# Graph attention layer followed by a routed mixture-of-experts feed-forward block

A Trainium2 kernel in raw Bass, and a series of changes to it. Each change is traced through the code, then its result is given.

The kernel normalises 16 token tiles of 128 rows, projects them, and forms attention sums over an adjacency matrix; it then routes each token to an expert and runs that expert's feed-forward layer. Each engine has its own program in one block: SP and Pool issue the DMAs, Scalar casts and applies table functions, Vector does statistics and low-order halves, and PE transposes and multiplies. In the first stage, `pipeline` runs turns -2 to 16, and in a turn each engine works on tiles at fixed lags, with most buffers doubled by tile parity. Nothing orders the engines except explicit semaphores, whose thresholds are mostly counted from the tile number. Many fp32 operands are split into high and low 16-bit halves so that the matrix products keep precision.

## The inputs

The reference program's inputs, by name, type and shape:

~~~text
x: float32 [2048, 512]
adj: float32 [2048, 2048]
L0_gnn_W_seq: float32 [512, 512]
L0_gnn_a1: float32 [32]
L0_gnn_a2: float32 [32]
L0_gnn_W_out: float32 [512, 512]
L0_gnn_b_out: float32 [512]
L0_ffn_router_w: float32 [512, 4]
L0_ffn_w1: float32 [4, 512, 2048]
L0_ffn_b1: float32 [4, 2048]
L0_ffn_w2: float32 [4, 2048, 512]
L0_ffn_b2: float32 [4, 512]
~~~

## The kernel

This version passes the check below. Parts that the changes do not touch are left out, as marked.

~~~python
import concourse.bass as bass
from concourse import mybir
from contextlib import ExitStack
def gat_moe_kernel(nc, x, adj, w_seq, a1, a2, w_out, b_out, router_w, w1, b1, w2, b2, out):
    fp32, fp16, bf16, i32 = mybir.dt.float32, mybir.dt.float16, mybir.dt.bfloat16, mybir.dt.int32
    ALU = mybir.AluOpType
    ACT = mybir.ActivationFunctionType
    X = mybir.AxisListType.X
    ds = bass.ds
    P = 128
    N, D = x.shape
    DH = a1.shape[0]
    H = D // DH
    NT = N // P
    KC = D // P
    C = DH + 1
    BD = 2 * C
    Q = 3
    ALPHA = 0.2
    EPS = 1e-5
    SCALE = 256.0
    UNSCALE = 1.0 / (SCALE * SCALE)
    STEEP = 2.0 ** 100
    PAIRS = H // 2
    HALF = NT // 2
    SLOTS = 6
    RING = 4
    G_RING = 8
    COMB_BASE = 1
    BD_STEPS = 8
    LOGITS_AT = 5
    EXP_AT = LOGITS_AT + 9
    ONEHOT_AT = EXP_AT + 7
    ROUTE_STEPS = ONEHOT_AT + 18
    FUSED = (5, 13)
    FUSED_LAST = (3, 8, 13)
    MADE = NT - len(FUSED)
    G_BASE = 2 * NT
    E, F = b1.shape
    FC = F // P
    SLOT = 2 * P
    TT = SLOT // P
    SLOTS_MOE = (N + E * (SLOT - 1)) // SLOT
    CH = 2 * KC
    W = D + 2
    HSCALE = 64.0
    ctx = ExitStack()
    with ctx:
        at = [16512]
        def sb(name, shape, dt, offset=None):
            size = {fp32: 4, i32: 4, fp16: 2, bf16: 2}[dt]
            for n in shape[1:]:
                size *= n
            if offset is None:
                offset = at[0]
                at[0] += (size + 31) // 32 * 32
            return nc.alloc_sbuf_tensor_at(name, shape, dt, offset=offset)
# ... lines 58 to 113 left out
        at[0] = bd_region
        x_in = [sb(f"x_in{b}", [P, D], fp32) for b in range(2)]
        adj_in = [sb(f"adj_in{b}", [P, N], fp32) for b in range(2)]
        adj_b = [sb(f"adj_b{b}", [P, N], bf16) for b in range(2)]
        xs = [sb(f"xs{b}", [P, D], fp32) for b in range(2)]
        x_hl = [sb(f"x_hl{b}", [P, 2, D], fp16) for b in range(2)]
# ... lines 120 to 123 left out
        rstd = [sb(f"rstd{b}", [P, 1], fp32) for b in range(2)]
        degree = [sb(f"degree{b}", [P, 1], fp32) for b in range(2)]
        alone = [sb(f"alone{b}", [P, 1], fp32) for b in range(2)]
        wf = sb("wf", [P, KC, D], fp32)
# ... lines 128 to 211 left out
        psum = ctx.enter_context(nc.psum_tensor("psum", [P, 8, 512], fp32))
# ... lines 213 to 215 left out
        sorted_x = nc.dram_tensor("sorted_x", [SLOTS_MOE * SLOT, W], fp32, kind="Internal").ap()
        x1_dram = nc.dram_tensor("x1_dram", [N, D], fp32, kind="Internal").ap()
        s1_dram = nc.dram_tensor("s1_dram", [H, N], fp32, kind="Internal").ap()
        def sem(name):
            return ctx.enter_context(nc.semaphore(name))
        passed = sem("passed")
        consts, consts0 = sem("consts"), sem("consts0")
        x_loaded = [sem(f"x_loaded{b}") for b in range(2)]
        adj_loaded = [sem(f"adj_loaded{b}") for b in range(2)]
        wq_loaded, wo_loaded, a_loaded, bo_loaded = sem("wq_loaded"), sem("wo_loaded"), sem("a_loaded"), sem("bo_loaded")
        wprod_done = sem("wprod_done")
# ... lines 227 to 230 left out
        hi_done, lo_done, xtr_done, xT_done = (sem(n) for n in ("hi_done", "lo_done", "xtr_done", "xT_done"))
        cast_done, alone_done, amax_done, atr_done, adjT_a, adjT_v = (sem(n) for n in ("cast_done", "alone_done", "amax_done", "atr_done", "adjT_a", "adjT_v"))
        proj_done, s_done, vals_done, s_copied = (sem(n) for n in ("proj_done", "s_done", "vals_done", "s_copied"))
        factors, top_mm, factors_act = sem("factors"), sem("top_mm"), sem("factors_act")
# ... lines 235 to 260 left out
        def at_least(eng, s, n):
            if not isinstance(n, int) or n > 0:
                eng.wait_ge(s, n)
        def wait_apart(eng, s, n):
            eng.wait_ge(s, n)
            eng.sem_inc(passed, 1)
        def chain(eng, s, ins, n):
            ins.then_inc(s, 1)
            eng.wait_ge(s, n)
        def chain_apart(eng, s, ins, n):
            ins.then_inc(s, 1)
            wait_apart(eng, s, n)
        x_t = x.rearrange("(t p) d -> p t d", p=P)
        adj_t = adj.rearrange("(t p) n -> p t n", p=P)
        x1_t = x1_dram.rearrange("(t p) d -> p t d", p=P)
        sorted_x_t = sorted_x.rearrange("(s p) d -> p s d", p=P)
        def pipeline(eng, first, steady, ebbing, end, body):
            def turn(i, b, k):
                def tile(lag):
                    if isinstance(i, int):
                        t = i + lag
                        return (t, t % 2, t // 2) if 0 <= t < NT else None
                    return i + lag, (b + lag) % 2, k + (b + lag) // 2
                return tile
            for i in range(first, steady):
                body(i, turn(i, i % 2, i // 2))
            with eng.Fori(steady // 2, ebbing // 2) as k:
                for b in range(2):
                    body(None, turn(2 * k + b, b, k))
            for i in range(ebbing, end):
                body(i, turn(i, i % 2, i // 2))
        FIRST_STAGE = (-2, 4, NT - 2, NT + 1)
        LAST_STAGE = (-1, KC + 2, NT - 2, NT + 5)
        def slot_loop(eng, body):
            body(0, 0, 0, True)
            body(1, 1, 0, True)
            with eng.Fori(1, SLOTS_MOE // 2) as k:
                body(2 * k, 0, k, True)
                body(2 * k + 1, 1, k, True)
            assert SLOTS_MOE % 2
            body(SLOTS_MOE - 1, 0, SLOTS_MOE // 2, False)
        def multiply_weights(eng, i):
            return eng.tensor_tensor(wprod[i].rearrange("p c (h d) -> p (c h) d", d=DH), wf[:, :, :].rearrange("p c (h d) -> p (c h) d", d=DH),
                                     aw[:, i:i + 1, :].to_broadcast([P, KC * H, DH]), ALU.mult)
        def make_bd(eng, made, work, h, slot, n):
            v = vals[:, :, ds(h * DH, DH)]
            fb = fac_b[:, :, ds(h, 1)]
            fd = fac_d[:, :, ds(h, 1)]
            dst = bd[:, ds(slot * (NT * Q * BD), NT * Q * BD)].rearrange("p (t q c) -> p t q c", t=NT, q=Q)
            eng.tensor_tensor(work[:, :, 0:DH], v, fb.to_broadcast([P, NT, DH]), ALU.mult).then_inc(made, 1)
            eng.tensor_tensor(work[:, :, C:C + DH], v, fd.to_broadcast([P, NT, DH]), ALU.mult).then_inc(made, 1)
            eng.tensor_copy(work[:, :, DH:C], fb).then_inc(made, 1)
            chain_apart(eng, made, eng.tensor_copy(work[:, :, C + DH:BD], fd), n + 4)
            chain_apart(eng, made, eng.tensor_copy(dst[:, :, 0, :], work[:, :, :]), n + 5)
            chain_apart(eng, made, eng.tensor_tensor(work[:, :, :], work[:, :, :], dst[:, :, 0, :], ALU.subtract), n + 6)
            chain_apart(eng, made, eng.tensor_copy(dst[:, :, 1, :], work[:, :, :]), n + 7)
            chain_apart(eng, made, eng.tensor_tensor(dst[:, :, 2, :], work[:, :, :], dst[:, :, 1, :], ALU.subtract), n + 8)
        block = ctx.enter_context(nc.Block())
        @block.sync
        def _(sp):
            def load_tile(t, b):
                at_least(sp, xs_done, t - 1)
                sp.dma_start(x_in[b][:, :], x_t[:, ds(t, 1), :]).then_inc(x_loaded[b], 16)
                at_least(sp, cast_done, t - 1)
                sp.dma_start(adj_in[b][:, :], adj_t[:, ds(t, 1), :]).then_inc(adj_loaded[b], 16)
            load_tile(0, 0)
            sp.dma_start(wf[:, :, :], w_seq.rearrange("(c p) n -> p c n", p=P)).then_inc(wq_loaded, 16)
            sp.dma_start(aw[:, 0, :], a1.partition_broadcast(P)).then_inc(a_loaded, 16)
            sp.dma_start(aw[:, 1, :], a2.partition_broadcast(P)).then_inc(a_loaded, 16)
            load_tile(1, 1)
            sp.dma_start(rw[:, :, :], router_w.rearrange("(c p) e -> p c e", p=P)).then_inc(rw_loaded, 16)
            with sp.Fori(1, NT // 2) as k:
                t = 2 * k
                load_tile(t, 0)
                load_tile(t + 1, 1)
            sp.wait_ge(s_copied, 3 * NT)
            sp.dma_start(s1_dram, s_row[0:H, :]).then_inc(s1_stored, 16)
            sp.wait_ge(s1_stored, 16)
            def load_row(h, b):
                at_least(sp, step_ready, 2 * MADE * (h - 1))
                if not isinstance(h, int):
                    sp.wait_ge(g_ready, G_BASE + 2 * NT * (h - 1))
                sp.dma_start(s1row[b][:, :], s1_dram[ds(h, 1), :].partition_broadcast(P)).then_inc(s1_loaded[b], 16)
            sp.wait_ge(factors, 9)
            load_row(0, 0)
            load_row(1, 1)
            with sp.Fori(1, H // 2) as k:
                h = 2 * k
                load_row(h, 0)
                load_row(h + 1, 1)
            sp.wait_ge(g_used, G_RING + 4 * NT * (PAIRS - 1))
            sp.dma_start(wo_f[:, :, :], w_out.rearrange("(c p) n -> p c n", p=P)).then_inc(wo_loaded, 16)
            sp.dma_start(bo_bc[:, :], b_out.partition_broadcast(P)).then_inc(bo_loaded, 16)
            sp.wait_ge(comb_done, COMB_BASE + 2 * H)
            def load_chunk(t, e, c):
                g = CH * t + c
                at_least(sp, w_hi_done, g - 1)
                at_least(sp, w_lo_done, g - 1)
                if c < KC:
                    src = w1[ds(e, 1), c * P:(c + 1) * P, :].rearrange("a p f -> p (a f)")
                    dst = stage[g % 2][:, :]
                else:
                    r = (c - KC) * (F // KC)
                    src = w2[ds(e, 1), r:r + F // KC, :].rearrange("a (q p) d -> p (a q) d", p=P)
                    dst = stage[g % 2][:, :].rearrange("p (q d) -> p q d", d=D)
                sp.dma_start(dst, src).then_inc(stage_loaded[g % 2], 16)
            sp.wait_ge(wlo_done, 3)
            sp.wait_ge(cleared, 16)
            for t in range(2):
                sp.dma_start(px[t][:, :], x_t[:, t, :]).then_inc(px_loaded[t], 16)
            for c in range(3):
                load_chunk(0, 0, c)
            for t in range(2, NT):
                sp.wait_ge(x1_done, t - 1)
                sp.dma_start(px[t % 2][:, :], x_t[:, t, :]).then_inc(px_loaded[t % 2], 16)
                if t + 1 < KC + 2:
                    load_chunk(0, 0, t + 1)
# ... lines 378 to 399 left out
        def _(pool):
# ... lines 401 to 424 left out
            COMB_STEPS = 4
# ... lines 426 to 444 left out
            def pair(p, prepare):
                if prepare:
                    wait_apart(pool, g_used, G_RING + 4 * NT * p)
                for hh in range(2):
                    for half in range(2):
                        if prepare and hh == 0:
                            h = 2 * p + 4 + half
                            make_bd(pool, bd_chain, bdf, h, h % SLOTS, (h - 2) * BD_STEPS)
                        combine(2 * p + hh, half, half, p % 2, hh, 4 * p + 2 * hh + half)
# ... lines 454 to 466 left out
                                       rden[b][:, :].rearrange("p (h a) -> p h a", a=1).to_broadcast([P, H, DH]), ALU.mult).then_inc(hn_done, 1)
                if tile(-4):
                    t, b, k = tile(-4)
                    wait_apart(pool, x1_done, t + 1)
                    pool.tensor_copy(x1[:, ds(t, 1), :].rearrange("p a d -> p (a d)"), x1_now[b][:, :]).then_inc(x1_kept, 1)
            pipeline(pool, *LAST_STAGE, last_stage)
            pool.wait_ge(cleared, 16)
            pool.wait_ge(route, ROUTE_STEPS)
            for t in range(NT):
                pool.wait_ge(xn_done, t + 1)
                pool.indirect_dma_start(out=sorted_x, out_offset=bass.IndirectOffsetOnAxis(ap=row_of[:, t:t + 1], axis=0),
                                        in_=xn[:, t, :], in_offset=None).then_inc(scattered, 16)
            pool.wait_ge(scattered, 16 * NT)
            pool.wait_ge(x1_stored, 16 * NT)
            def load_slot(t, b):
                if not isinstance(t, int):
                    wait_apart(pool, xg_lo_done, t - 1)
                else:
                    at_least(pool, xg_lo_done, t - 1)
                pool.dma_start(xg[b][:, :, :], sorted_x_t[:, ds(t * TT, TT), :]).then_inc(xg_loaded[b], 16)
            def slot(t, b, k, ahead):
                if ahead:
                    load_slot(t + 1, 1 - b)
                for tt in range(TT):
                    wait_apart(pool, row_done, TT * t + tt + 1)
                    pool.indirect_dma_start(out=out, out_offset=bass.IndirectOffsetOnAxis(ap=to_token[b][:, tt:tt + 1], axis=0),
                                            in_=y_sb[tt][:, :], in_offset=None).then_inc(out_stored[tt], 16)
                    if tt == 0 and ahead:
                        load_x1(t + 1, 1 - b)
            def load_x1(t, b):
                wait_apart(pool, tokens_known, t + 1)
                for tt in range(TT):
                    pool.indirect_dma_start(out=x1g[b][:, tt, :], out_offset=None, in_=x1_dram,
                                            in_offset=bass.IndirectOffsetOnAxis(ap=from_token[b][:, tt:tt + 1], axis=0)).then_inc(x1g_loaded[b], 16)
            load_slot(0, 0)
            load_x1(0, 0)
            slot_loop(pool, slot)
            for tt in range(TT):
                pool.wait_ge(out_stored[tt], 16 * SLOTS_MOE)
        @block.scalar
        def _(act):
            act.wait_ge(consts0, 2)
            def first_stage(i, tile):
                if i == 0:
                    act.wait_ge(wprep, 4)
                    act.activation(wa_hi[:, :, :], wa[:, :, :], ACT.Copy, scale=SCALE).then_inc(whi_done, 1)
                if tile(1):
                    t, b, k = tile(1)
                    act.wait_ge(mv_done, t + 1)
                    act.activation(std[b][:, :], mv[b][:, 1:2], ACT.Sqrt, bias=eps_col[:, :],
                                   scale=1.0 / (SCALE * SCALE)).then_inc(std_done, 1)
                if tile(0):
                    t, b, k = tile(0)
                    act.wait_ge(atr_done, 2 * t + 1)
                    act.activation(adjT[:, 0:NT // 2, ds(t * P, P)],
                                   bank[4].bitcast(bf16).rearrange("p (j c) -> p j c", c=P), ACT.Copy).then_inc(adjT_a, 1)
                if tile(1):
                    t, b, k = tile(1)
                    act.wait_ge(xs_done, t + 1)
                    at_least(act, xtr_done, t - 1)
                    act.activation(x_hl[b][:, 0, :], xs[b][:, :], ACT.Copy).then_inc(hi_done, 1)
                if i == -1:
                    act.wait_ge(wq_loaded, 16)
                    act.activation(wq_hi[:, :, :], wf[:, :, :], ACT.Copy, scale=SCALE).then_inc(whi_done, 1)
                if tile(2):
                    t, b, k = tile(2)
                    act.wait_ge(adj_loaded[b], 16 * (k + 1))
                    at_least(act, atr_done, 2 * (t - 1))
                    at_least(act, alone_done, t - 1)
                    act.activation(adj_b[b][:, :], adj_in[b][:, :], ACT.Copy, accum_out=degree[b][:, :]).then_inc(cast_done, 1)
                if tile(-1):
                    t, b, k = tile(-1)
                    act.wait_ge(proj_done, t + 1)
                    act.activation(vals[:, ds(t, 1), :], bank[2 + b], ACT.Copy, scale=UNSCALE).then_inc(vals_done, 1)
            pipeline(act, *FIRST_STAGE, first_stage)
            act.wait_ge(factors, 8)
            act.activation(fac_b[:, :, :], sy[:, :, :], ACT.Exp).then_inc(factors_act, 1)
            act.activation(fac_d[:, :, :], sy[:, :, :], ACT.Exp, scale=ALPHA).then_inc(factors_act, 1)
            act.activation(fac_a[:, :, :], sa[:, :, :], ACT.Exp).then_inc(factors_act, 1)
            act.activation(fac_c[:, :, :], sc[:, :, :], ACT.Exp).then_inc(factors_act, 1)
            act.wait_ge(factors_act, 4)
            act.wait_ge(factors, 9)
            def pair(p, fused):
                made = 0
                for hh in range(2):
                    h = 2 * p + hh
                    act.activation(bias_now[hh][:, :], steep_bias[:, :, ds(h, 1)].rearrange("p t a -> p (t a)"), ACT.Copy).then_inc(bias_done, 1)
                    act.wait_ge(bias_done, h + 1)
                    act.wait_ge(s1_loaded[hh], 16 * (p + 1))
                    for half in range(2):
                        w = 2 * hh + half
                        for j in range(NT):
                            if j in fused:
                                continue
                            back = [(ww, jj) for ww in range(-1, w + 1) for jj in range(NT)
                                    if jj not in (fused if ww >= 0 else FUSED) and (ww, jj) < (w, j)][-RING]
                            act.wait_ge(g_ready, G_BASE + 4 * NT * p + back[0] * NT + back[1] + 1)
                            ins = act.activation(steps[made % RING][:, :], s1row[hh][:, half * (N // 2):(half + 1) * (N // 2)],
                                                 ACT.Relu, bias=bias_now[hh][:, j:j + 1], scale=STEEP)
                            ins.then_inc(step_ready, 1)
                            made += 1
            with act.Fori(0, PAIRS - 1) as p:
                pair(p, FUSED)
            pair(PAIRS - 1, FUSED_LAST)
            def chunk_hi(t, b, c, k):
                act.wait_ge(stage_loaded[c % 2], 16 * ((CH // 2) * t + c // 2 + 1))
                if c == 0:
                    at_least(act, down_mm, TT * (t - 1))
                dst = wbuf[b][0][:, c, :] if c < KC else wbuf[b][2][:, (c - KC) * KC:(c - KC + 1) * KC, :].rearrange("p q d -> p (q d)")
                act.activation(dst, stage[c % 2][:, :], ACT.Copy, scale=SCALE).then_inc(w_hi_done, 1)
            act.wait_ge(wo_loaded, 16)
            act.activation(wo_hi[:, :, :], wo_f[:, :, :], ACT.Copy, scale=SCALE).then_inc(whi_done, 1)
            def last_stage(i, tile):
                if i is not None and 2 <= i < KC + 2:
                    chunk_hi(0, 0, i - 2, 0)
                if i is not None and NT + 1 <= i < NT + 3:
                    chunk_hi(0, 0, i - (NT + 1) + KC, 0)
                if tile(-4):
                    t, b, k = tile(-4)
                    act.wait_ge(x1tr_done, t + 1)
                    at_least(act, logit_mm, t - 1)
                    act.activation(x1T[b][:, :, :].rearrange("p c q -> p (c q)"), bank[4 + b], ACT.Copy).then_inc(x1T_done, 1)
                if tile(0):
                    t, b, k = tile(0)
                    act.wait_ge(htr_done, t + 1)
                    at_least(act, out_mm, t - 1)
                    act.activation(hT[b][:, :, :, :].rearrange("p a b c -> p (a b c)"), bank[b].bitcast(fp16), ACT.Copy).then_inc(hT_done, 1)
                if tile(-2):
                    t, b, k = tile(-2)
# ... lines 596 to 601 left out
                if tile(1):
                    t, b, k = tile(1)
                    act.wait_ge(hn_done, t + 1)
                    at_least(act, htr_done, t - 1)
                    act.activation(h_hl[b][:, 0, :], hn[b][:, :], ACT.Copy, scale=SCALE).then_inc(h_hi_done, 1)
            pipeline(act, *LAST_STAGE, last_stage)
            act.wait_ge(mv2_done, NT)
# ... lines 609 to 613 left out
            def tokens_hi(t, b, k):
                act.wait_ge(xg_loaded[b], 16 * (k + 1))
                at_least(act, xgtr_done, TT * t)
                act.activation(xg_hl[:, :, 0, :], xg[b][:, :, 0:D], ACT.Copy, scale=SCALE).then_inc(xg_hi_done, 1)
            def tokens_T(t, b):
                act.wait_ge(xgtr_done, TT * t + 1)
                at_least(act, up_mm, FC * (t - 1))
                act.activation(xgT[b][:, :, :, 0:P].rearrange("p a c q -> p (a c) q"), bank[6].bitcast(fp16).rearrange("p (a q) -> p a q", q=P), ACT.Copy).then_inc(xgT_a, 1)
            def slot(t, b, k, ahead):
                act.wait_ge(bias_loaded[b], 32 * (k + 1))
                for f in range(FC):
                    act.wait_ge(up_mm, FC * t + f + 1)
                    at_least(act, hid_lo, FC * t + f - 3)
                    act.activation(hid[f % 4][:, :], bank[f % 4][:, 0:SLOT], ACT.Gelu_apprx_tanh, bias=b1_now[b][:, f:f + 1], scale=UNSCALE).then_inc(gelu_done, 1)
                    if ahead and f % 4 == 3:
                        chunk_hi(t + 1, 1 - b, f // 4, k)
                if ahead:
                    tokens_hi(t + 1, 1 - b, k + b)
                    for c in range(KC, CH - 1):
                        chunk_hi(t + 1, 1 - b, c, k)
                    tokens_T(t + 1, 1 - b)
                    chunk_hi(t + 1, 1 - b, CH - 1, k)
            tokens_hi(0, 0, 0)
            tokens_T(0, 0)
            slot_loop(act, slot)
        @block.vector
        def _(dve):
            dve.sem_inc(g_ready, G_BASE)
            def weights():
                dve.wait_ge(wq_loaded, 16)
                dve.wait_ge(a_loaded, 32)
                multiply_weights(dve, 0).then_inc(wprep, 1)
                for i in range(2):
                    if i == 0:
                        dve.wait_ge(wprep, 1)
                    else:
                        dve.wait_ge(wprod_done, 1)
                    dve.tensor_reduce(wa[:, :, i * H:(i + 1) * H], wprod[i].rearrange("p c (h d) -> p c h d", d=DH), X, ALU.add).then_inc(wprep, 1)
                dve.wait_ge(consts, 9)
                dve.reciprocal(per_token[:, :], token_no[:, :]).then_inc(wprep, 1)
                dve.wait_ge(whi_done, 1)
                dve.scalar_tensor_tensor(wq_lo[:, :, :].rearrange("p c n -> p (c n)"), wf[:, :, :].rearrange("p c n -> p (c n)"), SCALE, wq_hi[:, :, :].rearrange("p c n -> p (c n)"), ALU.mult, ALU.subtract).then_inc(wlo_done, 1)
            def weights_low():
                dve.wait_ge(whi_done, 2)
                dve.scalar_tensor_tensor(wa_lo[:, :, :], wa[:, :, :], SCALE, wa_hi[:, :, :], ALU.mult, ALU.subtract).then_inc(wlo_done, 1)
            def first_stage(i, tile):
                if i == 0:
                    weights()
                if i == 1:
                    weights_low()
                if tile(1):
                    t, b, k = tile(1)
                    dve.wait_ge(x_loaded[b], 16 * (k + 1))
                    dve.bn_stats(stats[b][:, :], x_in[b][:, :]).then_inc(stats_done, 1)
                    at_least(dve, std_done, t - 1)
                    wait_apart(dve, stats_done, t + 1)
                    dve.bn_aggr(mv[b][:, :], stats[b][:, :]).then_inc(mv_done, 1)
                if tile(0):
                    t, b, k = tile(0)
                    dve.wait_ge(xtr_done, t + 1)
                    at_least(dve, s_done, t - 1)
                    dve.tensor_copy(xT[b][:, :, :, :].rearrange("p a b c -> p (a b c)"), bank[b].bitcast(fp16)).then_inc(xT_done, 1)
                if tile(1):
                    t, b, k = tile(1)
                    dve.wait_ge(std_done, t + 1)
                    dve.reciprocal(rstd[b][:, :], std[b][:, :]).then_inc(rstd_done, 1)
                    dve.wait_ge(rstd_done, t + 1)
                    at_least(dve, hi_done, t - 1)
                    dve.tensor_scalar(xs[b][:, :], x_in[b][:, :], mv[b][:, 0:1], rstd[b][:, :], ALU.subtract, ALU.mult).then_inc(xs_done, 1)
                    dve.wait_ge(cast_done, t + 1)
                    dve.tensor_scalar(alone[b][:, :], degree[b][:, :], 0.5, None, ALU.is_lt).then_inc(alone_done, 1)
                    dve.wait_ge(alone_done, t + 1)
                    dve.tensor_scalar(adj_b[b][:, :], adj_b[b][:, :], alone[b][:, :], None, ALU.max).then_inc(amax_done, 1)
                if tile(1):
                    t, b, k = tile(1)
                    dve.wait_ge(hi_done, t + 1)
                    dve.tensor_tensor(x_hl[b][:, 1, :], xs[b][:, :], x_hl[b][:, 0, :], ALU.subtract).then_inc(lo_done, 1)
                if tile(0):
                    t, b, k = tile(0)
                    dve.wait_ge(atr_done, 2 * t + 2)
                    dve.tensor_copy(adjT[:, NT // 2:NT, ds(t * P, P)], bank[5].bitcast(bf16).rearrange("p (j c) -> p j c", c=P)).then_inc(adjT_v, 1)
                if tile(-1):
                    t, b, k = tile(-1)
                    dve.wait_ge(s_done, t + 1)
                    dve.tensor_scalar(s_tok[:, ds(t, 1), :], bank[6 + b][:, 0:2 * H], UNSCALE, None, ALU.mult).then_inc(s_copied, 1)
                    dve.tensor_scalar(s_row[:, ds(t * P, P)], bank[6 + b][0:2 * H, P:2 * P], UNSCALE, None, ALU.mult).then_inc(s_copied, 1)
                    dve.reduce_max(top_tile[:, ds(t, 1)], bank[6 + b][0:2 * H, P:2 * P], X).then_inc(s_copied, 1)
            pipeline(dve, *FIRST_STAGE, first_stage)
            dve.wait_ge(s_copied, 3 * NT)
            chain(dve, factors, dve.reduce_max(top_row[:, :], top_tile[:, :], X), 1)
            chain(dve, factors, dve.tensor_scalar(top_diag[:, :], identf[0:2 * H, 0:2 * H], top_row[:, :], UNSCALE, ALU.mult, ALU.mult), 2)
            dve.wait_ge(top_mm, 1)
            chain(dve, factors, dve.tensor_copy(top[:, :], bank[0][:, 0:2 * H]), 3)
            top2 = top[:, H:2 * H].rearrange("p (a h) -> p a h", a=1).to_broadcast([P, NT, H])
            chain(dve, factors, dve.tensor_tensor(sx[:, :, :], s_tok[:, :, 0:H], top2, ALU.add), 4)
            dve.tensor_scalar(sa[:, :, :], sx[:, :, :], 1.0 - ALPHA, 0.0, ALU.mult, ALU.min).then_inc(factors, 1)
            dve.tensor_scalar(sc[:, :, :], sx[:, :, :], ALPHA - 1.0, 0.0, ALU.mult, ALU.min).then_inc(factors, 1)
            dve.tensor_tensor(sy[:, :, :], s_tok[:, :, H:2 * H], top2, ALU.subtract).then_inc(factors, 1)
            dve.tensor_scalar(steep_bias[:, :, :], s_tok[:, :, H:2 * H], STEEP, None, ALU.mult).then_inc(factors, 1)
            dve.tensor_scalar(neg_s2[:, :, :], s_tok[:, :, H:2 * H], -1.0, None, ALU.mult).then_inc(factors, 1)
            dve.wait_ge(factors_act, 2)
            dve.wait_ge(vals_done, NT)
            for h in range(2):
                make_bd(dve, bd_first, bdf_first, h, h, h * BD_STEPS)
            def copy_tails(pair, r):
                dst = tsum[:, ds((pair % 2) * (NT * 2 * C), NT * 2 * C)].rearrange("p (t g c) -> p t g c", t=NT, g=2)
                for g in range(2):
                    src = tails[r % 2][:, :, g * Q * C:(g + 1) * Q * C].rearrange("p t (q c) -> p t c q", q=Q)
                    ins = dve.tensor_reduce(dst[:, 4 * r:4 * r + 4, g, :], src, X, ALU.add)
                ins.then_inc(t_free, 1)
            for r in range(4):
                dve.wait_ge(t_done, r + 1)
                copy_tails(0, r)
            def pair(p, ahead, fused):
                made = 0
                for hh in range(2):
                    h = 2 * p + hh
                    dve.wait_ge(s1_loaded[hh], 16 * (p + 1))
                    for half in range(2):
                        w = 4 * p + 2 * hh + half
                        q0 = half * (N // 2)
                        for j in range(NT):
# ... lines 736 to 744 left out
                            ins.then_inc(g_ready, 1)
                            if j == 5 and ahead:
                                dve.wait_ge(t_done, w + 5)
                                dve.wait_ge(comb_done, COMB_BASE + 4 * p)
# ... lines 749 to 757 left out
            def chunk_lo(t, b, c):
                dve.wait_ge(w_hi_done, CH * t + c + 1)
                if c < KC:
                    hi, lo = wbuf[b][0][:, c, :], wbuf[b][1][:, c, :]
                else:
                    hi, lo = (wbuf[b][i][:, (c - KC) * KC:(c - KC + 1) * KC, :].rearrange("p q d -> p (q d)") for i in (2, 3))
                dve.scalar_tensor_tensor(lo, stage[c % 2][:, :], SCALE, hi, ALU.mult, ALU.subtract).then_inc(w_lo_done, 1)
            def last_stage(i, tile):
# ... lines 766 to 780 left out
                if tile(-3):
# ... lines 782 to 790 left out
                    dve.bn_stats(stats2[:, ds(t, 1), :].rearrange("p a d -> p (a d)"), x1_now[b][:, :]).then_inc(bn2_done, 1)
                if i is not None and 2 <= i < KC + 2:
                    chunk_lo(0, 0, i - 2)
            dve.wait_ge(whi_done, 3)
# ... lines 795 to 799 left out
            def step(ins):
                steps_done[0] += 1
                chain(dve, route, ins, steps_done[0])
            def free_step(ins):
                steps_done[0] += 1
                ins.then_inc(route, 1)
            def await_steps():
                dve.wait_ge(route, steps_done[0])
            def over_e(a):
                return a.rearrange("p (t a) -> p t a", a=1).to_broadcast([P, NT, E])
            def over_t(a):
                return a.rearrange("p (a e) -> p a e", a=1).to_broadcast([P, NT, E])
# ... lines 812 to 827 left out
            def normalise(t0, t1):
                for t in range(t0, t1):
                    dve.tensor_scalar(xn[:, t, 0:D], x1[:, t, :], mv2[:, t, 0:1], rstd2[:, t:t + 1], ALU.subtract, ALU.mult).then_inc(xn_done, 1)
            def running(mm, all_sums, after):
                dve.wait_ge(route_mm, mm)
                tile_sums = all_sums.rearrange("p (t e) -> p t e", e=E)
                for e in range(E):
                    free_step(dve.tensor_tensor_scan(before[:, :, e], zero_t[:, :], tile_sums[:, :, e], 0.0, ALU.add, ALU.add))
                await_steps()
                step(dve.tensor_tensor(upto[:, :, :], before[:, :, :], after.rearrange("p (t e) -> p t e", e=E), ALU.add))
# ... lines 838 to 878 left out
            def tokens_lo(t, b):
                dve.wait_ge(xg_hi_done, t + 1)
                dve.scalar_tensor_tensor(xg_hl[:, :, 1, :], xg[b][:, :, 0:D], SCALE, xg_hl[:, :, 0, :], ALU.mult, ALU.subtract).then_inc(xg_lo_done, 1)
                for tt in range(TT):
                    at_least(dve, out_stored[tt], 16 * (t - 1))
                last = xg[b][:, :, D + 1:W].rearrange("p t a -> p (t a)")
                n = 3 * t
                chain(dve, token_chain, dve.scalar_tensor_tensor(token_f[:, :], last, 0.0, row_in_slot[:, :], ALU.is_equal, ALU.mult), n + 1)
                chain(dve, token_chain, dve.tensor_tensor(token_f[:, :], token_f[:, :], last, ALU.subtract), n + 2)
                dve.tensor_scalar(to_token[b][:, :], token_f[:, :], float(N), None, ALU.add).then_inc(token_chain, 1)
                dve.tensor_scalar(from_token[b][:, :], token_f[:, :], -1.0, float(N), ALU.min, ALU.add).then_inc(tokens_known, 1)
            def tokens_T(t, b):
                dve.wait_ge(xgtr_done, TT * t + 2)
                dve.tensor_copy(xgT[b][:, :, :, P:2 * P].rearrange("p a c q -> p (a c) q"), bank[7].bitcast(fp16).rearrange("p (a q) -> p a q", q=P)).then_inc(xgT_v, 1)
            def finish_rows(t, tt, b, k):
                dve.wait_ge(down_mm, TT * t + tt + 1)
                at_least(dve, out_stored[tt], 16 * t)
                dve.scalar_tensor_tensor(y_sb[tt][:, :], bank[4 + tt], 1.0 / (SCALE * HSCALE), b2_now[b][:, :], ALU.mult, ALU.add).then_inc(y_done, 1)
                dve.wait_ge(y_done, TT * t + tt + 1)
                dve.wait_ge(x1g_loaded[b], 16 * TT * (k + 1))
                dve.scalar_tensor_tensor(y_sb[tt][:, :], y_sb[tt][:, :], xg[b][:, tt, D:D + 1], x1g[b][:, tt, :], ALU.mult, ALU.add).then_inc(row_done, 1)
            def slot(t, b, k, ahead):
                for f in range(FC):
# ... lines 902 to 907 left out
                    dve.scalar_tensor_tensor(hidT[:, 1, f, :], hid[f % 4][:, :], HSCALE, hidT[:, 0, f, :], ALU.mult, ALU.subtract).then_inc(hid_lo, 1)
                    if ahead and f % 4 == 3:
                        chunk_lo(t + 1, 1 - b, f // 4)
                if ahead:
# ... lines 912 to 923 left out
        def _(pe):
# ... lines 925 to 927 left out
            def first_stage(i, tile):
                if tile(0):
                    t, b, k = tile(0)
                    pe.wait_ge(lo_done, t + 1)
                    at_least(pe, xT_done, t - 1)
                    dst = bank[b].bitcast(fp16)
                    for n in range(2 * KC):
                        ins = pe.transpose(dst[:, n * P:(n + 1) * P], x_hl[b][:, n // KC, (n % KC) * P:(n % KC + 1) * P], ident16[:, :])
                    ins.then_inc(xtr_done, 1)
                    pe.wait_ge(amax_done, t + 1)
                    for half, copied in enumerate((adjT_a, adjT_v)):
                        at_least(pe, copied, t)
                        dst = bank[4 + half].bitcast(bf16)
                        for n in range(NT // 2):
                            j = half * (NT // 2) + n
                            ins = pe.transpose(dst[:, n * P:(n + 1) * P], adj_b[b][:, j * P:(j + 1) * P], identb[:, :])
                        ins.then_inc(atr_done, 1)
                if tile(-1):
                    t, b, k = tile(-1)
                    if i == 1:
                        pe.wait_ge(wlo_done, 2)
                    pe.wait_ge(xT_done, t + 1)
                    at_least(pe, vals_done, t - 1)
                    at_least(pe, s_copied, 3 * (t - 1))
                    for n, (c, s, w) in enumerate(terms):
                        ins = pe.matmul(bank[2 + b], xT[b][:, s, c, :], (wq_hi, wq_lo)[w][:, c, :], **ends.get(n, dict(start=False, stop=False)))
                    ins.then_inc(proj_done, 1)
                    for n, (c, s, w) in enumerate(terms):
                        pe.matmul(bank[6 + b][:, 0:2 * H], xT[b][:, s, c, :], (wa_hi, wa_lo)[w][:, c, :], **ends.get(n, dict(start=False, stop=False)))
                    for n, (c, s, w) in enumerate(terms):
                        ins = pe.matmul(bank[6 + b][0:2 * H, P:2 * P], (wa_hi, wa_lo)[w][:, c, :], xT[b][:, s, c, :], **ends.get(n, dict(start=False, stop=False)))
                    ins.then_inc(s_done, 1)
# ... lines 960 to 962 left out
            def all_neighbours(pair, r):
                src = bd[:, ds((pair % 3) * (2 * NT * Q * BD), 2 * NT * Q * BD)].rearrange("p (g t q c) -> p t g q c", g=2, t=NT, q=Q)
                for i in range(4):
                    it = 4 * r + i
                    for j in range(NT):
                        ins = pe.matmul(tails[r % 2][:, i, 0:2 * Q * C], adjT[:, j, it * P:(it + 1) * P], src[:, j, :, :, C:BD],
                                        start=(j == 0 and i % 2 == 0), stop=(j == NT - 1), skip_group_check=True)
                ins.then_inc(t_done, 1)
            pe.wait_ge(bd_first, 2 * BD_STEPS)
# ... lines 972 to 978 left out
            def pair(p, ahead):
                if ahead:
                    pe.wait_ge(bd_chain, BD_STEPS * (2 * p + 2))
                for hh in range(2):
                    src = bd[:, ds((p % 3) * (2 * NT * Q * BD) + hh * (NT * Q * BD), NT * Q * BD)].rearrange("p (t c) -> p t c", t=NT)
                    for half in range(2):
# ... lines 985 to 989 left out
                        for j in range(NT):
                            pe.wait_ge(g_ready, G_BASE + NT * w + j + 1)
                            for i in range(HALF):
                                ins = pe.matmul(sums[:, i, 0:Q * BD], gmask[j % G_RING][:, i * P:(i + 1) * P], src[:, j, :],
                                                start=(j == 0 and i % 2 == 0), stop=(j == NT - 1), skip_group_check=True)
                            ins.then_inc(g_used, 1)
            pair(0, True)
# ... lines 997 to 1039 left out
            def token_transposes(t):
                pe.wait_ge(xg_lo_done, t + 1)
                for tt, copied in enumerate((xgT_a, xgT_v)):
                    at_least(pe, copied, t)
                    dst = bank[6 + tt].bitcast(fp16)
                    for i in range(2 * KC):
                        ins = pe.transpose(dst[:, i * P:(i + 1) * P], xg_hl[:, tt, i // KC, (i % KC) * P:(i % KC + 1) * P], ident16[:, :])
                    ins.then_inc(xgtr_done, 1)
            def slot(t, b, k, ahead):
# ... lines 1049 to 1059 left out
                for tt in range(TT):
                    if tt == 1 and ahead:
                        token_transposes(t + 1)
                    at_least(pe, y_done, TT * t + tt - 1)
                    for f in range(FC):
                        if tt == 0:
                            pe.wait_ge(hid_lo, FC * t + f + 1)
                        for i, (s, w) in enumerate(((0, w2_hi), (0, w2_lo), (1, w2_hi))):
                            ins = pe.matmul(bank[4 + tt], hidT[:, s, f, tt * P:(tt + 1) * P], w[:, f, :], start=(f == 0 and i == 0), stop=(f == FC - 1 and i == 2))
                    ins.then_inc(down_mm, 1)
            token_transposes(0)
            slot_loop(pe, slot)
_INS = ['x', 'adj', 'L0_gnn_W_seq', 'L0_gnn_a1', 'L0_gnn_a2', 'L0_gnn_W_out', 'L0_gnn_b_out', 'L0_ffn_router_w',
        'L0_ffn_w1', 'L0_ffn_b1', 'L0_ffn_w2', 'L0_ffn_b2']
_OUTS = [((2048 + 256, 512), 'float32')]
def kernel(**inputs):
# ... lines 1076 to 1081 left out
    for name in _INS:
        a = _np.ascontiguousarray(inputs[name])
        arrays[f"in_{name}_dram"] = a
        args.append(nc.dram_tensor(f"in_{name}_dram", a.shape, _mybir.dt.from_np(a.dtype), kind="ExternalInput").ap())
    for i, (shape, dtype) in enumerate(_OUTS):
        dt = _mybir.dt.from_np(_np.dtype(dtype))
        args.append(nc.dram_tensor(f"out_{i}_dram", shape, dt, kind="ExternalOutput").ap())
# ... lines 1089 to 1092 left out
~~~

## The check

Each version is built for the chip and then run in the instruction-level simulator with its race detector on. The run must end, and the outputs must be finite and agree with the reference within bounds. A version can fail by a data race (a PSUM bank conflict among them), a semaphore race, a deadlock, NaN or inf, wrong values, a read of memory that it has not written, or a refusal by the build. The simulator fills memory that was never written with NaN and refuses most reads of bytes that still belong to an earlier tile.

## Change 1, to the kernel above

~~~diff
--- before.py
+++ after.py
@@ -323,10 +323,11 @@
                 sp.dma_start(x_in[b][:, :], x_t[:, ds(t, 1), :]).then_inc(x_loaded[b], 16)
                 at_least(sp, cast_done, t - 1)
                 sp.dma_start(adj_in[b][:, :], adj_t[:, ds(t, 1), :]).then_inc(adj_loaded[b], 16)
-            load_tile(0, 0)
+            sp.dma_start(x_in[0][:, :], x_t[:, 0, :]).then_inc(x_loaded[0], 16)
             sp.dma_start(wf[:, :, :], w_seq.rearrange("(c p) n -> p c n", p=P)).then_inc(wq_loaded, 16)
             sp.dma_start(aw[:, 0, :], a1.partition_broadcast(P)).then_inc(a_loaded, 16)
             sp.dma_start(aw[:, 1, :], a2.partition_broadcast(P)).then_inc(a_loaded, 16)
+            sp.dma_start(adj_in[0][:, :], adj_t[:, 0, :]).then_inc(adj_loaded[0], 16)
             load_tile(1, 1)
             sp.dma_start(rw[:, :, :], router_w.rearrange("(c p) e -> p c e", p=P)).then_inc(rw_loaded, 16)
             with sp.Fori(1, NT // 2) as k:
@@ -506,6 +507,11 @@
         @block.scalar
         def _(act):
             act.wait_ge(consts0, 2)
+            def cast_adj(t, b, k):
+                act.wait_ge(adj_loaded[b], 16 * (k + 1))
+                at_least(act, atr_done, 2 * (t - 1))
+                at_least(act, alone_done, t - 1)
+                act.activation(adj_b[b][:, :], adj_in[b][:, :], ACT.Copy, accum_out=degree[b][:, :]).then_inc(cast_done, 1)
             def first_stage(i, tile):
                 if i == 0:
                     act.wait_ge(wprep, 4)
@@ -657,8 +663,6 @@
                 dve.wait_ge(whi_done, 2)
                 dve.scalar_tensor_tensor(wa_lo[:, :, :], wa[:, :, :], SCALE, wa_hi[:, :, :], ALU.mult, ALU.subtract).then_inc(wlo_done, 1)
             def first_stage(i, tile):
-                if i == 0:
-                    weights()
                 if i == 1:
                     weights_low()
                 if tile(1):
@@ -680,6 +684,8 @@
                     dve.wait_ge(rstd_done, t + 1)
                     at_least(dve, hi_done, t - 1)
                     dve.tensor_scalar(xs[b][:, :], x_in[b][:, :], mv[b][:, 0:1], rstd[b][:, :], ALU.subtract, ALU.mult).then_inc(xs_done, 1)
+                    if i == -1:
+                        weights()
                     dve.wait_ge(cast_done, t + 1)
                     dve.tensor_scalar(alone[b][:, :], degree[b][:, :], 0.5, None, ALU.is_lt).then_inc(alone_done, 1)
                     dve.wait_ge(alone_done, t + 1)
~~~

The change issues the `adj_in[0]` load after the `wf` and `aw` loads, moves the Vector engine's `weights()` call from the start of turn 0 into turn -1 after `xs`, and defines an uncalled `cast_adj`. Two things are to be checked: whether every wait in `weights()` can be met before the Vector engine reaches `cast_done`, and whether `adj_loaded[0]` still counts one load per tile in order.

Vector reaches `weights()` in turn -1 after the steps that raise `mv_done` and `xs_done` to 1. The call waits for `wq_loaded` 16 and `a_loaded` 32, which come from one DMA of `wf` and two of `aw` that SP issues without a wait. `wprep` 1 is the call's own multiply. `wprod_done` and `consts` gate `wprod[1]`, a product of `wf` and `aw`, and `token_no`; the steps now behind the call (`alone`, the `adj_b` maximum, the low half of `x_hl`) feed neither, though the lines that produce them are left out. `whi_done` 1 is Scalar's `wq_hi`, which follows its cast of tile 0, `std` on `mv_done` 1 and `x_hl` on `xs_done` 1. Every wait can be met, and that cast raises `cast_done` to 1.

Tile 0's `adj_in[0]` load is SP's fifth DMA, with no wait ahead of it. The next load into that buffer, tile 2, sits behind `cast_done` 1, which Scalar raises only after `adj_loaded[0]` reached 16 and the buffer was read. One load at a time uses the semaphore, so tile 2k lands at `16 * (k + 1)`. The uncalled `cast_adj` emits nothing.

Verdict: it passes the check.

Result: the version passed the check.

## Change 2, to the kernel above

~~~diff
--- before.py
+++ after.py
@@ -327,6 +327,7 @@
             sp.dma_start(wf[:, :, :], w_seq.rearrange("(c p) n -> p c n", p=P)).then_inc(wq_loaded, 16)
             sp.dma_start(aw[:, 0, :], a1.partition_broadcast(P)).then_inc(a_loaded, 16)
             sp.dma_start(aw[:, 1, :], a2.partition_broadcast(P)).then_inc(a_loaded, 16)
+            sp.dma_start(adj_in[0][:, :], adj_t[:, 0, :]).then_inc(adj_loaded[0], 16)
             load_tile(1, 1)
             sp.dma_start(rw[:, :, :], router_w.rearrange("(c p) e -> p c e", p=P)).then_inc(rw_loaded, 16)
             with sp.Fori(1, NT // 2) as k:
~~~

The change adds a DMA of adjacency tile 0 into `adj_in[0]` after the `aw` loads, keeping `load_tile(0, 0)` as it is. Two things are to be checked: whether `adj_loaded[0]` at `16 * (k + 1)` means that the tile being cast has fully landed, and whether every DMA into `adj_in[0]` is ordered against the other writes and the Scalar engine's reads of that buffer.

`load_tile(0, 0)` already adds 16 to `adj_loaded[0]`, and the new DMA adds 16 more for the same tile. Scalar's wait for tile 0 is 16, which increments from either transfer can fill. Its wait for tile 2, with `k` = 1, is 32, which the two copies of tile 0 reach on their own. The count no longer means that the tile being cast has landed.

On SP's queue the order is `x_in[0]`, `adj_in[0]`, `wf`, two `aw` loads, and `adj_in[0]` again. In `load_tile(0, 0)` both `at_least` thresholds are -1 and emit nothing, and no wait stands before the new DMA. So two writes of `adj_in[0]` can be in flight together. The Trainium skill's DMA page states that descriptors on one engine's queue may finish writing out of order and that only a wait on the completion semaphore orders two DMAs; none is here. This write-write race is met while SP issues its sixth DMA, ahead of tile 2's early cast. The copies carry equal bytes, so the collision alone need not change a value; the miscount can, since tile 2's cast may read tile 0's bytes.

Verdict: it fails with a data race.

Result: the version failed with a data race.

~~~text
RaceCondition: Single-core race (core 0)
WRITE(adj_in0_113) without proper synchronization with prior op WRITE(adj_in0_113) that updates adj_loaded0 to 16, but this WRITE only waited on adj_loaded0 >= 0. Both are SDMA packets (numbered per (queue, engine) ring, over the whole run, in the order their producers registered them): prior is packets on HWDGE queue of SP (qSPDynamicHW) engines 0,1,2,3,4,5,6,7,8,9,10,11,12,13,14,15 (#1 on engine 0); current is packets on HWDGE queue of SP (qSPDynamicHW) engines 0,1,2,3,4,5,6,7,8,9,10,11,12,13,14,15 (#5 on engine 0): same ring (engine 0), but no packet from #1 up to (not including) #5 carries [cut]
[cut]
~~~

## Change 3, to the kernel above

~~~diff
--- before.py
+++ after.py
@@ -657,8 +657,6 @@
                 dve.wait_ge(whi_done, 2)
                 dve.scalar_tensor_tensor(wa_lo[:, :, :], wa[:, :, :], SCALE, wa_hi[:, :, :], ALU.mult, ALU.subtract).then_inc(wlo_done, 1)
             def first_stage(i, tile):
-                if i == 0:
-                    weights()
                 if i == 1:
                     weights_low()
                 if tile(1):
@@ -680,6 +678,8 @@
                     dve.wait_ge(rstd_done, t + 1)
                     at_least(dve, hi_done, t - 1)
                     dve.tensor_scalar(xs[b][:, :], x_in[b][:, :], mv[b][:, 0:1], rstd[b][:, :], ALU.subtract, ALU.mult).then_inc(xs_done, 1)
+                    if i == -1:
+                        weights()
                     dve.wait_ge(cast_done, t + 1)
                     dve.tensor_scalar(alone[b][:, :], degree[b][:, :], 0.5, None, ALU.is_lt).then_inc(alone_done, 1)
                     dve.wait_ge(alone_done, t + 1)
~~~

The change moves the Vector engine's `weights()` call from the start of turn 0 into turn -1, between the `xs` step and the wait on `cast_done`. Two things are to be checked: whether the Scalar engine can raise `whi_done` to 1 without a Vector step that follows `weights()`, and whether `wq_loaded`, `a_loaded`, `wprod_done` and `consts` reach their thresholds independently of later Vector work.

`whi_done` reaches 1 through `wq_hi` in Scalar's turn -1. Ahead of it Scalar casts tile 0 on `adj_loaded[0]` 16, computes `std` on `mv_done` 1, writes the high half of `x_hl` on `xs_done` 1, and waits for `wq_loaded` 16; the `xtr_done` threshold is -1 and emits nothing. Vector raises `mv_done` at `bn_aggr` and `xs_done` at `xs`, both ahead of `weights()`. So `wq_hi` needs no Vector step behind the call.

`wq_loaded` 16 is one SP DMA and `a_loaded` 32 is two; `load_tile(0, 0)` ahead of them has thresholds of -1, so SP issues them without a wait. The move lets `weights()` overtake only three Vector steps of tile 0: `alone`, the `adj_b` maximum and the low half of `x_hl`. `wprod[1]` is a product of `wf` and `aw` in `multiply_weights`, and `consts` gates `token_no`; the lines that produce them are left out, but none of the three results enters either. With one call, `wprep` still ends at 4 for Scalar's wait, and `wlo_done` reaches 2 only with `wa_lo`. The wait on `cast_done` 1 behind the call is answered by Scalar's turn -2.

Verdict: it passes the check.

Result: the version passed the check.
